# A change to a kernel

A Trainium2 kernel in raw Bass. Each change is traced through the code before it is run; then its result is given, and at the end why.

## The inputs

The reference program's inputs, by name, type and shape:

~~~text
x: float32 [2, 512, 256]
ctx_1024: float32 [2, 1024, 256]
mask_BxS2_if0: int32 [2, 1024]
g_xattn: float32 [4]
g_ffn: float32 [4]
L0_xattn_Wk: float32 [256, 256]
L0_xattn_bk: float32 [256]
L0_xattn_Wv: float32 [256, 256]
L0_xattn_bv: float32 [256]
L0_xattn_Wq: float32 [256, 256]
L0_xattn_bq: float32 [256]
L0_xattn_Woff: float32 [80, 256]
L0_xattn_boff: float32 [80]
L0_xattn_Wo: float32 [256, 256]
L0_xattn_bo: float32 [256]
L0_ffn_rhs: float32 [256, 256]
L1_xattn_Wq: float32 [16, 256, 8]
L1_xattn_Wk: float32 [16, 256, 8]
L1_xattn_Wv: float32 [16, 256, 8]
L1_xattn_Wo: float32 [128, 256]
L1_ffn_Wg: float32 [256, 8]
L1_ffn_bg: float32 [8]
L1_ffn_W1: float32 [8, 256, 1024]
L1_ffn_W2: float32 [8, 1024, 256]
L2_xattn_Wq: float32 [256, 256]
L2_xattn_bq: float32 [256]
L2_xattn_Wk: float32 [256, 256]
L2_xattn_bk: float32 [256]
L2_xattn_Wv: float32 [256, 256]
L2_xattn_bv: float32 [256]
L2_xattn_Wo: float32 [256, 256]
L2_xattn_bo: float32 [256]
L2_ffn_w1_w: float32 [1024, 256]
L2_ffn_w1_s: float32 [1024]
L2_ffn_w2_w: float32 [1024, 256]
L2_ffn_w2_s: float32 [1024]
L2_ffn_h1_w: float32 [1024, 1024]
L2_ffn_h1_s: float32 [1024]
L2_ffn_h2_w: float32 [1024, 1024]
L2_ffn_h2_s: float32 [1024]
L2_ffn_w3_w: float32 [256, 1024]
L2_ffn_w3_s: float32 [256]
L3_xattn_Wq: float32 [256, 32]
L3_xattn_bq: float32 [32]
L3_xattn_Wk: float32 [256, 32]
L3_xattn_bk: float32 [32]
L3_xattn_Wv: float32 [256, 32]
L3_xattn_bv: float32 [32]
L3_xattn_Wo: float32 [32, 256]
L3_xattn_bo: float32 [256]
L3_ffn_W_r: float32 [256, 256]
L3_ffn_W_k: float32 [256, 256]
L3_ffn_W_v: float32 [256, 256]
L3_ffn_mu_r: float32 [256]
L3_ffn_mu_k: float32 [256]
~~~

## The kernel

This version passes the check below. Parts that the changes do not touch are left out, as marked.

~~~python
from contextlib import ExitStack
import concourse.bass as bass
from concourse import mybir
F32 = mybir.dt.float32
BF16 = mybir.dt.bfloat16
F32R = mybir.dt.float32r
I32 = mybir.dt.int32
ALU = mybir.AluOpType
ACT = mybir.ActivationFunctionType
AX = mybir.AxisListType
P = 128
D = 256
DC = D // P
B = 2
S = 512
M = 1024
T = B * S
NT = T // P
QT = S // P
CT = B * M
NCT = CT // P
CH = 512
# ... lines 23 to 27 left out
WIN = 8
# ... lines 29 to 31 left out
ATT = {1: (16, 8, 256 ** -0.5), 2: (16, 16, 0.25), 3: (8, 4, 1.0 / float(32.0 ** 0.5))}
HG = 4
KT = M // P
# ... lines 35 to 48 left out
def keys_and_queries(gi):
    layer = lambda i: next(l for l in ATT if i < GROUP0[l + 1])
# ... lines 51 to 64 left out
CTX_SLOT = 4
# ... lines 66 to 70 left out
PBUFS = 4
# ... lines 72 to 75 left out
def schedule(l):
# ... lines 77 to 79 left out
    for b in range(B - 1):
        first = (b + 1) * batch * KT + CTX_SLOT + 1
# ... lines 82 to 118 left out
E_MOE, F_MOE = 8, 1024
# ... lines 120 to 124 left out
UP_PER_BANK = CH // CAP
MOE_BUFS = 3
F_GLU = 1024
NF = F_GLU // P
GC = F_GLU
UP_FS = GC // (2 * DC * P)
UP_CHUNKS = NF // UP_FS
W3_CHUNKS = NF * D // GC
GLU_HALF = list(range(UP_CHUNKS + 2 * NF))
# ... lines 134 to 140 stand in the diff
    c = GLU_ORDER[n]
    return glu_half(n) * BLOCKS + ((c + 1) * UP_FS if c < UP_CHUNKS else NF + c + 1 - UP_CHUNKS)
def glu_buffer(n):
    return sum(c < W3_FIRST for c in GLU_ORDER[:n]) % 2
def build(nc, io):
    with ExitStack() as ctx:
        def sb(name, shape, dt=F32):
            return ctx.enter_context(nc.sbuf_tensor(name, shape, dt))
        def sem(name):
            return ctx.enter_context(nc.semaphore(name))
        st_bank = [ctx.enter_context(nc.psum_tensor(f"st_bank{i}", [P, 2, CH], F32)) for i in range(2)]
        bank = [st_bank[i // 2][:, i % 2, :] for i in range(4)]
        bank += [ctx.enter_context(nc.psum_tensor(f"bank{i}", [P, CH], F32))[:, :] for i in range(4, 8)]
# ... lines 154 to 158 left out
        x = sb("x", [P, NT, D])
        xn = sb("xn", [P, NT, D])
        xnT = sb("xnT", [P, DC, T])
# ... lines 162 to 167 stand in the diff
        onesb = sb("onesb", [P, P], BF16)
        zero_row = sb("zero_row", [P, D // 2])
        before = sb("before", [P, P], BF16)
        bnst = sb("bnst", [P, NT, 6])
        mv = sb("mv", [P, NT, 2])
        rstd = sb("rstd", [P, NT])
        minus_half = sb("minus_half", [P, NT])
        tgx = sb("tgx", [P, 4])
        tgf = sb("tgf", [P, 4])
        gx = sb("gx", [P, 4])
        gf = sb("gf", [P, 4])
# ... lines 179 to 181 left out
        g_a = [[sb(f"g_a{i}{j}", [P, NF, CH], F32R) for j in range(2)] for i in range(2)]
        g_w = [[sb(f"g_w{i}{j}", [P, GC], F32R) for j in range(2)] for i in range(2)]
        g_w3 = [sb(f"g_w3{j}", [P, NF, D], F32R) for j in range(2)]
        GLU_WORDS = 4 * NF * CH + 4 * GC + 2 * NF * D
        arena_rest = sb("arena_rest", [P, ARENA - GLU_WORDS])
        class Region:
            def __init__(self, at=0):
                self.at = at
            def take(self, shape, dt=F32):
                n = 1
                for s in shape:
                    n *= s
                words = n if dt in (F32, I32) else (n + 1) // 2
                ap = arena[:, self.at:self.at + words]
                self.at += words
                assert self.at <= ARENA, self.at
                if dt != F32:
                    ap = ap.bitcast(dt)
                if len(shape) == 2:
                    ap = ap.rearrange("p (a b) -> p a b", a=shape[0])
                elif len(shape) == 3:
                    ap = ap.rearrange("p (a b c) -> p a b c", a=shape[0], b=shape[1])
                elif len(shape) == 4:
                    ap = ap.rearrange("p (a b c d) -> p a b c d", a=shape[0], b=shape[1], c=shape[2])
                return ap
        w = {}
        for l in ATT:
            e = ATT[l][0] * ATT[l][1]
            w[l] = dict(
                q=sb(f"wq{l}", [P, DC, e]), o=sb(f"wo{l}", [min(e, P), (e + P - 1) // P, D]),
                bq=sb(f"bq{l}", [min(e, P), (e + P - 1) // P]) if l > 1 else None,
                bo=sb(f"bo{l}", [1, D]) if l > 1 else None)
        vaug = {l: sb(f"vaug{l}", [P, NCT, ATT[l][0], ATT[l][1] + 1]) for l in ATT}
        wo0 = sb("wo0", [P, DC, D])
        bo0 = sb("bo0", [1, D])
        chain_dve, chain_act, chain_pool = sem("chain_dve"), sem("chain_act"), sem("chain_pool")
# ... lines 218 to 221 left out
        kv0_mm, kv0_evac, kv0_ready = sem("kv0_mm"), sem("kv0_evac"), sem("kv0_ready")
        table_written = [sem(f"table_written{i}") for i in range(4)]
# ... lines 224 to 230 stand in the diff
        gen_ld, gen_used, gen_chain = sem("gen_ld"), sem("gen_used"), sem("gen_chain")
        ctxn_ready, ctxT_mm, ctxT_ready = sem("ctxn_ready"), sem("ctxT_mm"), sem("ctxT_ready")
        out_mm, x_ready = sem("out_mm"), sem("x_ready")
# ... lines 234 to 256 left out
        unit_yT, unit_turn, over_yT, over_turn = (sem(n) for n in ("unit_yT", "unit_turn", "over_yT", "over_turn"))
        unit_st = [sem(f"unit_st{i}") for i in range(2)]
# ... lines 259 to 264 stand in the diff
        stored = sem("stored")
        var_ready, rstd_ready = sem("var_ready"), sem("rstd_ready")
# ... lines 267 to 270 left out
        a_pr = [r.take([CH]) for _ in range(PBUFS)]
        a_ph = [[r.take([CH], BF16) for _ in range(3)] for _ in range(PBUFS)]
        l0_from = r.at
        w0kv_at = r.at
        a_w0kv = r.take([DC, 2 * D])
        a_bkv = r.take([2 * D])
        w0q_at = r.at
# ... lines 278 to 282 left out
        kv0_at = r.at
# ... lines 284 to 293 left out
        a_cov, a_gpos, a_gwrap = r.take([4]), r.take([WIN]), r.take([WIN])
        ctx0 = xn
        end_l0 = r.at
# ... lines 297 to 304 left out
        assert HK * WIN <= DC * (D + HK)
        a_gW = Region(kv0_at).take([HK, WIN])
        gwin = xnT[:, :, :].rearrange("p c t -> p (c t)").rearrange("p (j e) -> p j e", j=WIN)
        a_mask = a_prod[0]
        a_iref = a_W[:, 0].rearrange("p a j -> p (a j)").bitcast(I32)
        a_ref = a_W[:, 1].rearrange("p a j -> p (a j)")
# ... lines 311 to 316 stand in the diff
        prob = [r.take([HG, S]) for _ in range(3)]
# ... lines 318 to 320 left out
        pvs = xnT[:, 1, CH:2 * CH]
        rsum = r.take([QT, HG])
        qf = [r.take([CH]) for _ in range(2)]
        qr = [r.take([CH]) for _ in range(2)]
        qph = [[r.take([CH], BF16) for _ in range(3)] for _ in range(2)]
        after_att = r.at
# ... lines 327 to 341 left out
        over_n, over_end = sums[0][:, E_MOE:], sums[3][:, E_MOE:]
# ... lines 343 to 348 stand in the diff
        assert r.at <= after_att
        r = Region(GLU_WORDS)
        assert r.at >= after_att
        g_raw = [r.take([GC]) for _ in range(GLU_RAW)]
        gsc = r.take([4, NF])
        gs3 = r.take([D])
        g_tmp = [r.take([CH]) for _ in range(2)]
        g_silu = [r.take([CH]) for _ in range(2)]
# ... lines 357 to 367 left out
        assert r.at <= kv0_at + 4 * 2 * D
        i8xq, i8xT = r.take([NT, D], BF16), r.take([DC, T], BF16)
        i8xr, i8xsc, i8sc_bc = r.take([NT]), r.take([NT]), r.take([D])
        assert r.at <= kv0_at + 4 * 2 * D + NT * D
# ... lines 372 to 377 left out
            def link(self, ins):
                self.n += 1
                ins.then_inc(self.s, 1)
                self.eng.wait_ge(self.s, self.n)
# ... lines 382 to 384 left out
        def _(sp):
            def ld(dst, src, s):
                sp.dma_start(dst, src).then_inc(s, 16)
# ... lines 388 to 439 left out
            sp.wait_ge(flag_ready, 1)
# ... lines 441 to 497 left out
            def moe_loads():
                sp.wait_ge(x_ready, 3 * NT)
# ... lines 500 to 526 left out
                sp.sem_inc(units_done, 1)
            def glu_chunk_load(n):
                sp.dma_start(g_raw[n % GLU_RAW], io["glu_w"][GLU_ORDER[n]]).then_inc(glu_raw[n % GLU_RAW], 16)
            def glu_first_loads():
                sp.wait_ge(x_ready, 4 * NT)
# ... lines 532 to 536 left out
            def glu_loads():
                for n in range(GLU_RAW, len(GLU_ORDER)):
                    sp.wait_ge(glu_split, n - GLU_RAW + 1)
                    glu_chunk_load(n)
            def mix_loads():
                sp.wait_ge(x_ready, 7 * NT)
# ... lines 543 to 546 left out
            sp.wait_ge(x_ready, 2 * NT)
# ... lines 548 to 558 left out
            for t in range(NT):
                sp.wait_ge(x_ready, 8 * NT - NT + t + 1)
# ... lines 561 to 563 left out
        def _(pool):
# ... lines 565 to 569 left out
            pool.memset(onesf[:], 1.0).then_inc(consts_ready, 1)
# ... lines 571 to 612 left out
            def shift_rows(l):
                for g in range(NGROUPS[l]):
                    gi = GROUP0[l] + g
                    if g == 0:
                        pool.wait_ge(x_ready, 2 * l * NT)
# ... lines 618 to 643 left out
        def _(act):
            ch = Chain(act, chain_act)
            def ln_evac(stage):
                for i in range(4):
                    c, h = i % 2, i // 2
                    act.wait_ge(xnT_mm, LN_AT[stage] * 4 + i + 1)
                    act.activation(xnT[:, c, h * CH:(h + 1) * CH], bank[i], ACT.Copy).then_inc(xnT_ready, 1)
            def ctx_evac(l, width):
                n, ec = min(P, width), max(1, width // P)
                for i in range(2 * ec):
                    c, h = i % ec, i // ec
                    act.wait_ge(ctxT_mm, CTX_BANKS0[l] + i + 1)
                    act.activation(xnT[0:n, c, h * CH:(h + 1) * CH], bank[i][0:n, :], ACT.Copy).then_inc(ctxT_ready, 1)
            def kv0_store(t):
                b, i = t // KT, t % KT
                act.wait_ge(kv0_ready, t + 1)
                src = a_kv0[t % 4]
                act.dma_start(kv_table[b, BACK + i * P:BACK + (i + 1) * P, :], src).then_inc(table_written[t % 4], 16)
                if i < QT:
                    n = min(P, ROWS - (BACK + M + i * P))
                    act.dma_start(kv_table[b, BACK + M + i * P:BACK + M + i * P + n, :], src[0:n]).then_inc(table_written[t % 4], 16)
                if i == KT - 1:
                    act.dma_start(kv_table[b, 0:BACK, :], src[P - BACK:P]).then_inc(table_written[t % 4], 16)
# ... lines 667 to 675 left out
            def row_weights(t):
                act.wait_ge(dist_ready, t + 1)
                act.activation(a_W[:, t], a_W[:, t], ACT.Relu, bias=onesf[:, 0:1]).then_inc(w_ready, 1)
# ... lines 679 to 681 left out
            for c in range(DC):
                for h in range(2):
                    act.wait_ge(qT0_mm, 2 * c + h + 1)
                    act.activation(a_qT0[:, c, h * CH:(h + 1) * CH], bank[QT_BANKS[2 * c + h]], ACT.Identity, bias=a_bq0T[:, c:c + 1]).then_inc(qT0_ready, 1)
# ... lines 686 to 701 left out
            def store_parts(k):
                l, n, c, q = chunk_of(k)
                act.wait_ge(prepk_lo, k + 1)
                for i in range(3):
                    act.dma_start(kparts[l][i, c * P:c * P + n, q * CH:(q + 1) * CH], a_ph[k % PBUFS][i][0:n]).then_inc(prep_st[k % PBUFS], 16)
            def prepare(k):
# ... lines 708 to 713 left out
                src, dst = bank[2 + k % 2][0:n, :], a_ph[k % PBUFS][0][0:n]
# ... lines 715 to 739 left out
            def i8_evac():
# ... lines 741 to 745 left out
                for i in range(4):
                    c, h = i % 2, i // 2
                    act.wait_ge(i8_tr, DC + i + 1)
                    act.activation(i8xT[:, c, h * CH:(h + 1) * CH], bank[i][:, 0:CH // 2].bitcast(BF16), ACT.Copy).then_inc(i8_qT, 1)
            i8_evac()
            def q_store(l, k):
# ... lines 752 to 754 left out
                for i in range(3):
                    act.dma_start(qparts[l][i, c * P:c * P + n, q * CH:(q + 1) * CH], qph[k % 2][i][0:n]).then_inc(qp_st[k % 2], 16)
            def attention(l):
# ... lines 758 to 774 left out
                for step in schedule(l):
# ... lines 776 to 795 left out
                    elif step[0] == "heads":
                        _, (b, c), place = step
                        act.wait_ge(ctxT_mm, CTX_BANKS0[l] + b * EC[l] + c + 1)
                        act.activation(xnT[0:n, c, b * CH:(b + 1) * CH], bank[TURN_BANKS[place % 3]][0:n, :], ACT.Copy).then_inc(ctxT_ready, 1)
# ... lines 800 to 805 left out
            def hidden(n, up, ready, down):
                for i in range(ups):
                    act.wait_ge(up, n * ups + i + 1)
                    if n >= 2 and i == 0:
# ... lines 810 to 817 stand in the diff
                for j in range(OVER):
# ... lines 819 to 822 left out
            act.wait_ge(glu_ld, 16 * 5)
            for a in range(2 * BLOCKS):
                layer, f = a // NF % 3, a % NF
                act.wait_ge(glu_mm, a + 1)
                if a >= 2:
                    act.wait_ge(act_split, a - 1)
                if layer == 0:
                    ins = act.activation(g_silu[a % 2], bank[f % 2], ACT.Silu, scale=gsc[:, 0, f:f + 1])
                else:
                    ins = act.activation(g_tmp[a % 2], bank[4 + f % 2], ACT.Gelu, scale=gsc[:, 1 + layer, f:f + 1])
                ins.then_inc(glu_act, 1)
# ... lines 834 to 836 left out
            for i in range(B * DC):
                h, c = i // DC, i % DC
                act.wait_ge(rk_mm, i + 1)
                act.activation(kact[:, c, h * CH:(h + 1) * CH], bank[i], ACT.Relu).then_inc(rk_act, 1)
# ... lines 841 to 844 left out
        def _(pe):
            def transposes(src, dst_sem, base, width, ready, ready0):
# ... lines 847 to 854 left out
            def project_out(stage, wmat, width, bias, l):
                n, ec = min(P, width), max(1, width // P)
                for t in range(NT):
                    if t % QT == 0:
                        pe.wait_ge(ctxT_ready, CTX_BANKS0[l] + (t // QT + 1) * ec)
                    if t >= 2:
                        pe.wait_ge(x_ready, stage * NT + t - 1)
# ... lines 862 to 866 left out
                    ins.then_inc(out_mm, 1)
            def kv0_products(first, last):
                for t in range(first, last):
# ... lines 870 to 873 left out
                    for c in range(DC):
                        ins = pe.matmul(bank[4 + t % 2], ctxT[:, c, t * P:(t + 1) * P], a_w0kv[:, c, :], start=(c == 0), stop=(c == DC - 1))
# ... lines 876 to 882 left out
            for c in range(DC):
                for h in range(2):
                    for i in range(DC):
                        ins = pe.matmul(bank[QT_BANKS[2 * c + h]], a_w0q[:, i, c * P:(c + 1) * P], xnT[:, i, h * CH:(h + 1) * CH], start=(i == 0), stop=(i == DC - 1))
# ... lines 887 to 894 left out
            for t in range(NT):
                o = q0_bank(t)
                for i in range(DC):
# ... lines 898 to 906 stand in the diff
                l, n, c, q = chunk_of(k)
                if k >= 2:
                    pe.wait_ge(prepk_rest, k - 1)
                for i in range(DC):
                    ins = pe.matmul(bank[2 + k % 2][0:n, :], a_wkv[l][:, i, c * P:c * P + n], ctxT[:, i, q * CH:(q + 1) * CH], start=(i == 0), stop=(i == DC - 1))
                ins.then_inc(prepk_mm, 1)
                for l in ATT:
# ... lines 914 to 917 left out
                    for i in range(DC):
                        ins = pe.matmul(o, ctxT[:, i, k * P:(k + 1) * P], a_wkv[l][:, i, EW[l]:2 * EW[l]], start=(i == 0), stop=(i == DC - 1 and l == 1))
                    if l > 1:
                        ins = pe.matmul(o, onesf[0:1, :], a_bv[l][0:1, 0:EW[l]], start=False, stop=True)
# ... lines 922 to 932 left out
            pe.wait_ge(x_ready, NT)
# ... lines 934 to 944 left out
            for t in range(NT):
                if t % QT == 0:
                    pe.wait_ge(i8_qT, DC + 1 + (t // QT + 1) * DC)
                if t >= 2:
                    pe.wait_ge(x_ready, NT + t - 1)
                for c in range(DC):
                    ins = pe.matmul(bank[4 + t % 2][:, 0:D], i8xT[:, c, t * P:(t + 1) * P], i8wT[:, c, :], start=(c == 0), stop=(c == DC - 1))
                ins.then_inc(out_mm, 1)
            def attention(l):
# ... lines 954 to 1026 left out
                def output(which, place):
# ... lines 1028 to 1030 left out
                    for j in range(2):
# ... lines 1032 to 1037 left out
                        ins.then_inc(out_mm, 1)
# ... lines 1039 to 1075 left out
            pe.matmul(bank[5][:, 0:NT * E_MOE], onesf[:], mskd.rearrange("p t e -> p (t e)"), start=True, stop=True).then_inc(den_mm, 1)
# ... lines 1077 to 1128 left out
            over = pe.value_load(over_i[0:1, OVER:OVER + 1], min_val=0, max_val=1)
            with pe.If(over):
                pe.wait_ge(unit_y, E_MOE)
                for j in range(OVER):
                    pe.wait_ge(over_w, 48 * (j + 1))
                    unit_transposes(j, unit_in[:, 0], over_tr, over_xT)
# ... lines 1135 to 1187 stand in the diff
            pe.wait_ge(fin_ld, 16 * 5)
            for i in range(B * DC):
# ... lines 1190 to 1192 left out
                for k in range(DC):
                    ins = pe.matmul(bank[i], mwk[:, k, c * P:(c + 1) * P], xk[:, k, h * CH:(h + 1) * CH], start=(k == 0), stop=(k == DC - 1))
# ... lines 1195 to 1210 left out
        def _(dve):
            ch = Chain(dve, chain_dve)
            def statistics(stage, t):
                dve.wait_ge(x_ready, (stage - 1) * NT + t + 1)
                return dve.bn_stats(bnst[:, t, :], x[:, t, :])
            def normalise(stage):
                if stage:
                    ch.link(statistics(stage, NT - 1))
                else:
                    dve.wait_ge(ld_x, 16)
                    for t in range(NT):
                        ins = dve.bn_stats(bnst[:, t, :], x[:, t, :])
                    ch.link(ins)
                for t in range(NT):
                    ins = dve.bn_aggr(mv[:, t, :], bnst[:, t, :])
                ins.then_inc(var_ready, 1)
                dve.wait_ge(var_ready, stage + 1)
                dve.wait_ge(rstd_ready, stage + 1)
                for t in range(NT):
                    dve.tensor_scalar(xn[:, t, :], x[:, t, :], mv[:, t, 0:1], rstd[:, t:t + 1], ALU.subtract, ALU.mult).then_inc(xn_ready, 1)
            def add_out(stage, tg, banks=4):
                for t in range(NT):
                    dve.wait_ge(out_mm, OUT_AT[stage] * NT + t + 1)
                    dve.scalar_tensor_tensor(x[:, t, :], bank[banks + t % 2][:, 0:D], tg, x[:, t, :], ALU.mult, ALU.add).then_inc(x_ready, 1)
# ... lines 1235 to 1250 left out
            tt = a_t.rearrange("p t k -> p (t k)")
# ... lines 1252 to 1260 left out
            for b, h in halves:
                ins = dve.tensor_scalar(tt[:, h], u[:, h], a_rlen[:, b:b + 1], MAGIC, ALU.mult, ALU.add)
            ch.link(ins)
            for b, h in halves:
                ins = dve.tensor_scalar(tt[:, h], tt[:, h], -MAGIC, a_msum[:, b:b + 1], ALU.add, ALU.mult)
            ch.link(ins)
            ch.link(dve.tensor_tensor(u, u, tt, ALU.subtract))
            for b, h in halves:
                ins = dve.tensor_scalar(tt[:, h], u[:, h], a_msum[:, b:b + 1], 0.0, ALU.mult, ALU.is_lt)
            ch.link(ins)
            for b, h in halves:
                ins = dve.scalar_tensor_tensor(u[:, h], tt[:, h], a_msum[:, b:b + 1], u[:, h], ALU.mult, ALU.add)
# ... lines 1273 to 1278 left out
            ch.link(dve.tensor_scalar(tt, tt, float(BACK), None, ALU.add))
            ch.link(dve.tensor_scalar(a_wrap, tt, float(M // 2), float(-M), ALU.is_ge, ALU.mult))
# ... lines 1281 to 1288 stand in the diff
                dve.scalar_tensor_tensor(W, W, -1.0, W, ALU.mult, ALU.min).then_inc(dist_ready, 1)
            def scores0(prod, S_out):
                return dve.tensor_reduce(S_out.rearrange("p h j -> p j h"), prod.rearrange("p j (h d) -> p j h d", h=H0), AX.X, ALU.add)
# ... lines 1292 to 1297 left out
            def rest(k):
# ... lines 1299 to 1302 left out
                src, dst, hi = bank[2 + k % 2][0:n, :], a_pr[k % PBUFS][0:n], a_ph[k % PBUFS][0][0:n]
                if l == 1:
                    ins = dve.tensor_tensor(dst, src, hi, ALU.subtract)
                else:
                    ins = dve.scalar_tensor_tensor(dst, src, a_bk[l][0:n, c:c + 1], hi, ALU.add, ALU.subtract)
                ins.then_inc(prepk_rest, 1)
            def kv0_rows(first, last):
                for t in range(first, last):
# ... lines 1311 to 1318 left out
            for t in range(NT):
# ... lines 1320 to 1325 left out
                ch.link(dve.tensor_reduce(a_sc[:, t, :], a_tmp, AX.X, ALU.add))
                kv0_rows(min(NCT, KT + 2 + 2 * t), min(NCT, KT + 4 + 2 * t))
                if t >= REST_LAG:
# ... lines 1329 to 1335 stand in the diff
            gen_links = [0]
            def general(loop0, use):
                with dve.If(uncovered):
                    for i in range(4):
                        dve.wait_ge(table_written[i], 16 * table_dmas(NCT - 4 + i))
                    if loop0 == 0:
                        dve.sem_inc(gen_used, 1)
                    for t in range(NT):
                        def link(ins):
                            gen_links[0] += 1
                            ins.then_inc(gen_chain, 1)
                            dve.wait_ge(gen_chain, gen_links[0])
                        link(dve.tensor_copy(a_gpos, a_pos[:, t, :]))
                        first = gen_links[0]
                        with dve.Fori(1, M // WIN) as s:
                            done = [0]
                            def step(ins):
                                done[0] += 1
                                ins.then_inc(gen_chain, 1)
                                dve.wait_ge(gen_chain, (s - 1) * GEN_LINKS + (first + done[0]))
# ... lines 1356 to 1388 left out
            def sum_rows(t):
                dve.wait_ge(prod_ready, NT + t + 1)
                dve.tensor_reduce(ctx0[:, t, :], a_prod[t % 2].rearrange("p j e -> p e j"), AX.X, ALU.add).then_inc(prodV_used, 1)
            dve.wait_ge(kv0_mm, NCT)
            def window_weights(t):
# ... lines 1394 to 1398 left out
                dve.tensor_reduce(a_A[t % 3], a_tmp.rearrange("p (h k) j -> p h j k", h=H0), AX.X, ALU.add).then_inc(attw_ready, 1)
# ... lines 1400 to 1412 left out
            dve.sem_inc(ctxn_ready, NT)
# ... lines 1414 to 1437 left out
            for t in range(NT):
                dve.wait_ge(out_mm, OUT_AT[1] * NT + t + 1)
                ch.link(dve.scalar_tensor_tensor(xn[:, t, :], bank[4 + t % 2][:, 0:D], i8xsc[:, t:t + 1], i8sc_bc, ALU.mult, ALU.mult))
                dve.scalar_tensor_tensor(x[:, t, :], xn[:, t, :], tgf[:, 0:1], x[:, t, :], ALU.mult, ALU.add).then_inc(x_ready, 1)
                if t:
                    statistics(2, t - 1)
            def attention(l):
                H, dh, _ = ATT[l]
                n = min(P, EW[l])
                def split_queries(first, last):
                    for k in range(QCH0[l] + first, QCH0[l] + last):
                        dve.wait_ge(qp_evac, k + 1)
                        hi, mid, lo = qph[k % 2]
                        ch.link(dve.tensor_tensor(qr[k % 2][0:n], qf[k % 2][0:n], hi[0:n], ALU.subtract))
                        ch.link(dve.tensor_copy(mid[0:n], qr[k % 2][0:n]))
                        dve.tensor_tensor(lo[0:n], qr[k % 2][0:n], mid[0:n], ALU.subtract).then_inc(qp_split, 1)
# ... lines 1454 to 1457 left out
                def reduce_half(uu, place):
# ... lines 1459 to 1464 left out
                    dve.tensor_reduce(mxh[gi % 2][:, col, hf:hf + 1], bank[TURN_BANKS[place % 3]], AX.X, ALU.max).then_inc(max_red, 1)
                    if uu % HALVES == HALVES - 1:
# ... lines 1467 to 1469 left out
                        dve.tensor_reduce(mxg[gi % 2], mxh[gi % 2], AX.X, ALU.max).then_inc(max_fin, 1)
# ... lines 1471 to 1485 left out
                for step in schedule(l):
# ... lines 1487 to 1494 left out
                    elif step[0] == "out":
                        _, (b, i), place = step
                        t = b * QT + 2 * i
                        dve.wait_ge(out_mm, OUT_AT[2 * l] * NT + t + 2)
                        dve.scalar_tensor_tensor(x[:, t:t + 2, :], bank[TURN_BANKS[place % 3]].rearrange("p (j d) -> p j d", j=2), tgx[:, l:l + 1],
                                                 x[:, t:t + 2, :], ALU.mult, ALU.add).then_inc(x_ready, 2)
# ... lines 1501 to 1534 left out
            for i in range(3):
                src = sums[i][:, E_MOE - 2 ** i:2 * E_MOE - 2 ** i]
# ... lines 1537 to 1554 left out
            ch.link(dve.tensor_reduce(gate_tok, gate, AX.X, ALU.add))
            dve.tensor_scalar(gate_tok, gate_tok, float(T), tgf[:, 1:2], ALU.mult, ALU.mult).then_inc(gate_ready, 1)
            for j in range(OVER):
                ins = dve.tensor_scalar(over_cmp[:, j], over_end, j + 0.5, None, ALU.is_lt)
            ch.link(ins)
            ch.link(dve.tensor_reduce(over_f[:, 0:OVER], over_cmp, AX.X, ALU.add))
            ch.link(dve.tensor_scalar(over_f[:, 0:OVER], over_f[:, 0:OVER], float(E_MOE - 1), None, ALU.min))
            ch.link(dve.tensor_scalar(over_f[:, OVER:OVER + 1], over_end[:, E_MOE - 1:E_MOE], 0.5, None, ALU.is_gt))
# ... lines 1563 to 1571 left out
                    dve.wait_ge(turn, n - 1)
                dve.tensor_copy(unit_outT[n % 2], bank[4 + n % 2][:, 0:DC * CAP].rearrange("p (c s) -> p c s", c=DC)).then_inc(yT, 1)
# ... lines 1574 to 1579 stand in the diff
                    if e - 1 >= 2:
                        dve.wait_ge(unit_st[(e - 1) % 2], 16 * ((e - 1) // 2))
                    copy_out(e - 1, unit_out[(e - 1) % 2], unit_turn, unit_y)
                if e + 1 < E_MOE:
# ... lines 1584 to 1589 stand in the diff
                for i in range(2):
                    dve.wait_ge(unit_st[i], 16 * E_MOE // 2)
                for j in range(OVER):
                    copy_in(j, over_tr, over_xT, over_up)
                    copy_returned(j, over_down, over_yT, over_turn)
# ... lines 1595 to 1600 stand in the diff
                if t:
# ... lines 1602 to 1608 stand in the diff
            def split_tokens(h):
# ... lines 1610 to 1619 stand in the diff
                else:
                    hi, lo = (v[:] for v in g_w[glu_buffer(n)])
# ... lines 1622 to 1628 stand in the diff
                    dve.wait_ge(out_mm, OUT_AT[5] * NT + t + 1)
                    ch.link(dve.tensor_tensor(xn[:, t, :], bank[6 + t % 2][:, 0:D], gs3, ALU.mult))
# ... lines 1631 to 1657 stand in the diff
            dve.wait_ge(fin_ld, 16 * 5)
            ch.link(dve.tensor_scalar(mom, mmu, -1.0, 1.0, ALU.mult, ALU.add))
            dve.wait_ge(xnT_ready, (LN_AT[7] + 1) * 4)
            for i, dst in ((1, xk), (0, xr)):
                for b in range(B):
                    lo, hi = b * S, (b + 1) * S
                    for c in range(DC):
                        ch.link(dve.tensor_scalar(dst[:, c, lo:hi], xnT[:, c, lo:hi], mmu[:, i, c:c + 1], None, ALU.mult))
                        dve.scalar_tensor_tensor(dst[:, c, lo + 1:hi], xnT[:, c, lo:hi - 1], mom[:, i, c:c + 1], dst[:, c, lo + 1:hi],
                                                 ALU.mult, ALU.add).then_inc(mix_ready, 1)
            for i in range(B * DC):
                h, c = i // DC, i % DC
                dve.wait_ge(rk_act, i + 1)
                ka = kact[:, c, h * CH:(h + 1) * CH]
                dve.tensor_tensor(ka, ka, ka, ALU.mult).then_inc(rk_sq, 1)
            for t in range(NT):
# ... lines 1674 to 1678 left out
                dve.scalar_tensor_tensor(x[:, t, :], rv[:, t, :], tgf[:, 3:4], x[:, t, :], ALU.mult, ALU.add).then_inc(x_ready, 1)
def kernel(**inputs):
# ... lines 1681 to 1687 left out
    cols = lambda v: v.reshape(-1, min(P, v.size)).T
    up = _np.stack([a["L2_ffn_w1_w"].T, a["L2_ffn_w2_w"].T]).reshape(2, DC, P, UP_CHUNKS, UP_FS * P).transpose(3, 2, 0, 1, 4)
    hidden = [a[f"L2_ffn_h{i}_w"].T.reshape(NF, P, NF, P).transpose(2, 1, 0, 3) for i in (1, 2)]
    last = a["L2_ffn_w3_w"].T.reshape(W3_CHUNKS, NF // W3_CHUNKS, P, D).transpose(0, 2, 1, 3)
# ... lines 1692 to 1710 left out
    io, feed = {}, {}
    for name, v in arrays.items():
        feed[f"in_{name}"] = _np.ascontiguousarray(v)
        io[name] = nc.dram_tensor(f"in_{name}", feed[f"in_{name}"].shape, _mybir.dt.from_np(feed[f"in_{name}"].dtype), kind="ExternalInput").ap()
# ... lines 1715 to 1718 left out
~~~

## The check

Each version is built for the chip and then run in the instruction-level simulator with its race detector on. The run must end, and the outputs must be finite and agree with the reference within bounds. A version can fail by a data race, a semaphore race, a deadlock, NaN or inf, wrong values, a read of memory that it has not written, or a refusal by the build. The simulator fills memory that was never written with NaN and refuses most reads of bytes that still belong to an earlier tile.

## Change 1, to the kernel above

~~~diff
--- before.py
+++ after.py
@@ -134,7 +134,12 @@
 W3_FIRST = len(GLU_HALF)
 GLU_ORDER = GLU_HALF[:-NF] + [W3_FIRST + i for i in range(W3_CHUNKS)] + GLU_HALF[-NF:] + GLU_HALF
 GLU_RAW = 3
+GLU_CHUNKS = W3_FIRST + W3_CHUNKS
+SCAN_EACH = -(-GLU_CHUNKS // E_MOE)
+BF16_REST = 0xFFFF
 BLOCKS = 3 * NF
+def raw_loads(n):
+    return len(range(n % GLU_RAW, GLU_CHUNKS, GLU_RAW)) + n // GLU_RAW + 1
 def glu_half(n):
     return int(n >= len(GLU_HALF) + W3_CHUNKS)
 def glu_blocks(n):
@@ -162,6 +167,8 @@
         with nc.sbuf_tensor("ctxT", [P, DC, CT], F32) as ctxT:
             pass
         g_x = [sb(f"g_x{i}", [P, DC, T], F32R) for i in range(2)]
+        scan_buf = [ctxT[:, i // 2, i % 2 * GC:(i % 2 + 1) * GC] for i in range(GLU_RAW)]
+        scan_bits = ctxT[:, 1, GC:2 * GC].bitcast(I32)
         ident = sb("ident", [P, P])
         identb = sb("identb", [P, P], BF16)
         onesf = sb("onesf", [P, P])
@@ -224,7 +231,7 @@
         xn_ready, xnT_mm, xnT_ready = sem("xn_ready"), sem("xnT_mm"), sem("xnT_ready")
         qT0_mm, qT0_ready, q0_mm, q0_ready, off_mm = (sem(n) for n in ("qT0_mm", "qT0_ready", "q0_mm", "q0_ready", "off_mm"))
         dist_ready, w_ready = sem("dist_ready"), sem("w_ready")
-        cov_ready, cov_mm, flag_ready = sem("cov_ready"), sem("cov_mm"), sem("flag_ready")
+        sum_ready, sum_mm, flag_ready = sem("sum_ready"), sem("sum_mm"), sem("flag_ready")
         win_ld = [sem(f"win_ld{i}") for i in range(NWIN)]
         prod_ready, prodK_used, prodV_used = (sem(n) for n in ("prod_ready", "prodK_used", "prodV_used"))
         sub0_ready, exp0_ready, attw_ready = sem("sub0_ready"), sem("exp0_ready"), sem("attw_ready")
@@ -259,6 +266,7 @@
         over_w, over_tr, over_xT, over_up, over_hid, over_down, over_y, over_st = (sem(n) for n in (
             "over_w", "over_tr", "over_xT", "over_up", "over_hid", "over_down", "over_y", "over_st"))
         glu_raw = [sem(f"glu_raw{i}") for i in range(GLU_RAW)]
+        scan_done, tokens_split = sem("scan_done"), sem("tokens_split")
         glu_ld, glu_split, glu_mm, glu_act, act_split = (sem(n) for n in ("glu_ld", "glu_split", "glu_mm", "glu_act", "act_split"))
         fin_ld, mix_ready, rk_mm, rk_act, rk_sq, fv_mm, rv_ready = (sem(n) for n in (
             "fin_ld", "mix_ready", "rk_mm", "rk_act", "rk_sq", "fv_mm", "rv_ready"))
@@ -311,6 +319,7 @@
         a_ipos = a_W[:, 2].rearrange("p a j -> p (a j)")[:, 0:NT * WIN + NT].bitcast(I32)
         a_wrap = a_W[:, 3].rearrange("p a j -> p (a j)")
         flag_i = sb("flag_i", [1, 1], I32)
+        low_flags = sb("low_flags", [1, 2], I32)
         r = Region()
         Kc = [r.take([HG, M], BF16) for _ in range(3)]
         Qc = [r.take([HG, S], BF16) for _ in range(3)]
@@ -343,6 +352,7 @@
         assert E_MOE == 2 ** 3
         onehot_b = r.take([NT, E_MOE], BF16)
         limits = r.take([OVER, E_MOE])
+        low_sum = r.take([1])
         over_cmp, over_f = r.take([OVER, E_MOE]), r.take([OVER + 1])
         slot_i = r.take([NT], I32)
         over_i = r.take([OVER + 1], I32)
@@ -810,8 +820,15 @@
                         act.wait_ge(down, n - 1)
                     act.activation(hid[n % 2][:, i * UP_PER_BANK:(i + 1) * UP_PER_BANK, :],
                                    bank[i % 4][:, 0:UP_PER_BANK * CAP].rearrange("p (f s) -> p f s", s=CAP), ACT.Relu).then_inc(ready, 1)
+            def scan_loads(first, last):
+                for n in range(first, min(last, GLU_CHUNKS)):
+                    if n >= GLU_RAW:
+                        act.wait_ge(scan_done, n - GLU_RAW + 1)
+                    act.dma_start(scan_buf[n % GLU_RAW], io["glu_w"][n]).then_inc(glu_raw[n % GLU_RAW], 16)
+            scan_loads(0, GLU_RAW)
             for e in range(E_MOE):
                 hidden(e, unit_up, unit_hid, unit_down)
+                scan_loads(GLU_RAW + e * SCAN_EACH, GLU_RAW + (e + 1) * SCAN_EACH)
             act.wait_ge(over_ready, 1)
             over = act.value_load(over_i[0:1, OVER:OVER + 1], min_val=0, max_val=1)
             with act.If(over):
@@ -898,9 +915,9 @@
                     ins = pe.matmul(o, xnT[:, i, t * P:(t + 1) * P], a_w0q[:, i, :], start=(i == 0), stop=(i == DC - 1))
                 ins.then_inc(q0_mm, 1)
             kv0_products(KT, NCT)
-            pe.wait_ge(cov_ready, 1)
+            pe.wait_ge(sum_ready, 1)
             pe.wait_ge(kv0_ready, NCT)
-            pe.matmul(bank[4][0:1, 0:1], onesf[:, 0:1], a_cov[:, 0:1], start=True, stop=True).then_inc(cov_mm, 1)
+            pe.matmul(bank[4][0:1, 0:1], onesf[:, 0:1], a_cov[:, 0:1], start=True, stop=True).then_inc(sum_mm, 1)
             pe.wait_ge(ld_prep, 16 * 7)
             pe.wait_ge(q0_ready, NT)
             for k in range(KCHUNKS):
@@ -1135,53 +1152,65 @@
                     unit_up_products(j, 0, over_up, over_hid, over_xT)
                     unit_down_products(j, 0, over_hid, over_down, over_yT)
                     unit_turn_back(j, over_yT, over_turn, over_y)
+            pe.wait_ge(sum_ready, 2)
+            pe.matmul(bank[6][0:1, 0:1], onesf[:, 0:1], low_sum, start=True, stop=True).then_inc(sum_mm, 1)
+            pe.wait_ge(flag_ready, 3)
             ln_transposes(4)
             attention(2)
             ln_transposes(5)
             pe.wait_ge(xnT_ready, (LN_AT[5] + 1) * 4)
-            def split_products(out, stationary, moving, first, last):
-                for i, (a, b) in enumerate(((0, 0), (0, 1), (1, 0))):
-                    ins = pe.matmul(out, stationary[a], moving[b], start=(first and i == 0), stop=(last and i == 2))
-                return ins
-            for n, c in enumerate(GLU_ORDER):
-                if c >= W3_FIRST:
-                    continue
-                h = glu_half(n)
-                pe.wait_ge(glu_split, n + 1)
-                wbuf = g_w[glu_buffer(n)]
-                if c < UP_CHUNKS:
-                    for i in range(UP_FS):
-                        f = c * UP_FS + i
-                        a = h * BLOCKS + f
-                        if a >= 2:
-                            pe.wait_ge(act_split, a - 1)
-                        for j in range(2):
-                            for k in range(DC):
-                                at = (j * DC + k) * UP_FS * P + i * P
-                                ins = split_products(bank[2 * j + f % 2], [v[:, at:at + P] for v in wbuf], [v[:, k, h * CH:(h + 1) * CH] for v in g_x],
-                                                     k == 0, k == DC - 1)
+            def gated_unit(low_weights):
+                def split_products(out, weights, tokens, weights_stay, first, last):
+                    pairs = [(0, 0), (0, 1)] + [(1, 0)] * low_weights
+                    for i, (a, b) in enumerate(pairs):
+                        stationary, moving = (weights[a], tokens[b]) if weights_stay else (tokens[b], weights[a])
+                        ins = pe.matmul(out, stationary, moving, start=(first and i == 0), stop=(last and i == len(pairs) - 1))
+                    return ins
+                for n, c in enumerate(GLU_ORDER):
+                    if c >= W3_FIRST:
+                        continue
+                    h = glu_half(n)
+                    pe.wait_ge(glu_split, n + 1)
+                    wbuf = g_w[glu_buffer(n)]
+                    if c < UP_CHUNKS:
+                        pe.wait_ge(tokens_split, (h + 1) * DC)
+                        for i in range(UP_FS):
+                            f = c * UP_FS + i
+                            a = h * BLOCKS + f
+                            if a >= 2:
+                                pe.wait_ge(act_split, a - 1)
+                            for j in range(2):
+                                for k in range(DC):
+                                    at = (j * DC + k) * UP_FS * P + i * P
+                                    ins = split_products(bank[2 * j + f % 2], [v[:, at:at + P] for v in wbuf], [v[:, k, h * CH:(h + 1) * CH] for v in g_x], True,
+                                                         k == 0, k == DC - 1)
+                            ins.then_inc(glu_mm, 1)
+                    else:
+                        layer, f = 1 + (c - UP_CHUNKS) // NF, (c - UP_CHUNKS) % NF
+                        a = h * BLOCKS + layer * NF + f
+                        src = g_a[(layer - 1) % 2]
+                        pe.wait_ge(glu_act, a - 1)
+                        for j in range(NF):
+                            if f == 0:
+                                pe.wait_ge(act_split, a - NF + j + 1)
+                            ins = split_products(bank[4 + f % 2], [v[:, j * P:(j + 1) * P] for v in wbuf], [v[:, j, :] for v in src], True, j == 0, j == NF - 1)
                         ins.then_inc(glu_mm, 1)
-                else:
-                    layer, f = 1 + (c - UP_CHUNKS) // NF, (c - UP_CHUNKS) % NF
-                    a = h * BLOCKS + layer * NF + f
-                    src = g_a[(layer - 1) % 2]
-                    pe.wait_ge(glu_act, a - 1)
-                    for j in range(NF):
-                        if f == 0:
-                            pe.wait_ge(act_split, a - NF + j + 1)
-                        ins = split_products(bank[4 + f % 2], [v[:, j * P:(j + 1) * P] for v in wbuf], [v[:, j, :] for v in src], j == 0, j == NF - 1)
-                    ins.then_inc(glu_mm, 1)
-                if c == len(GLU_HALF) - 1:
-                    if h == 0:
-                        pe.wait_ge(glu_split, GLU_ORDER.index(W3_FIRST + W3_CHUNKS - 1) + 1)
-                    pe.wait_ge(act_split, (h + 1) * BLOCKS)
-                    for q in range(QT):
-                        t = h * QT + q
-                        if t >= 2:
-                            pe.wait_ge(x_ready, 5 * NT + t - 1)
-                        for j in range(NF):
-                            ins = split_products(bank[6 + t % 2][:, 0:D], [v[:, j, q * P:(q + 1) * P] for v in g_a[0]], [v[:, j, :] for v in g_w3], j == 0, j == NF - 1)
-                        ins.then_inc(out_mm, 1)
+                    if c == len(GLU_HALF) - 1:
+                        if h == 0:
+                            pe.wait_ge(glu_split, GLU_ORDER.index(W3_FIRST + W3_CHUNKS - 1) + 1)
+                        pe.wait_ge(act_split, (h + 1) * BLOCKS)
+                        for q in range(QT):
+                            t = h * QT + q
+                            if t >= 2:
+                                pe.wait_ge(x_ready, 5 * NT + t - 1)
+                            for j in range(NF):
+                                ins = split_products(bank[6 + t % 2][:, 0:D], [v[:, j, :] for v in g_w3], [v[:, j, q * P:(q + 1) * P] for v in g_a[0]], False, j == 0, j == NF - 1)
+                            ins.then_inc(out_mm, 1)
+            low, no_low = (pe.value_load(low_flags[0:1, i:i + 1], min_val=0, max_val=1) for i in range(2))
+            with pe.If(no_low):
+                gated_unit(False)
+            with pe.If(low):
+                gated_unit(True)
             ln_transposes(6)
             attention(3)
             ln_transposes(7)
@@ -1281,8 +1310,8 @@
             ch.link(dve.tensor_tensor(tt, tt, a_wrap, ALU.add))
             ch.link(dve.tensor_scalar(a_wrap, tt, 0.0, None, ALU.is_ge))
             ch.link(dve.scalar_tensor_tensor(tt, tt, float(WIN - 1), a_wrap, ALU.is_le, ALU.mult))
-            dve.tensor_reduce(a_cov[:, 0:1], tt, AX.X, ALU.add).then_inc(cov_ready, 1)
-            dve.wait_ge(cov_ready, 1)
+            dve.tensor_reduce(a_cov[:, 0:1], tt, AX.X, ALU.add).then_inc(sum_ready, 1)
+            dve.wait_ge(sum_ready, 1)
             def row_weights(t):
                 W = a_W[:, t]
                 ch.link(dve.tensor_tensor(W, bc(a_u[:, t, :].unsqueeze(2), [P, HK, WIN]), bc(a_pos[:, t, :].unsqueeze(1), [P, HK, WIN]), ALU.subtract))
@@ -1329,7 +1358,7 @@
                     rest(t - REST_LAG)
                 if t + 2 < NT:
                     row_weights(t + 2)
-            dve.wait_ge(cov_mm, 1)
+            dve.wait_ge(sum_mm, 1)
             dve.tensor_scalar(flag_i[:], bank[4][0:1, 0:1], float(P * NT * HK) - 0.5, None, ALU.is_lt).then_inc(flag_ready, 1)
             dve.wait_ge(flag_ready, 1)
             uncovered = dve.value_load(flag_i[0:1, 0:1], min_val=0, max_val=1)
@@ -1574,6 +1603,14 @@
             def copy_out(n, out, turn, y):
                 dve.wait_ge(turn, n + 1)
                 dve.tensor_copy(out[0:SUB], bank[7][0:SUB].rearrange("p (i d) -> p i d", i=2)).then_inc(y, 1)
+            def scan(n):
+                dve.wait_ge(glu_raw[n % GLU_RAW], 16 * (n // GLU_RAW + 1))
+                chunk = scan_buf[n % GLU_RAW].bitcast(I32)
+                if n == 0:
+                    dve.tensor_copy(scan_bits, chunk).then_inc(scan_done, 1)
+                else:
+                    dve.wait_ge(scan_done, n)
+                    dve.tensor_tensor(scan_bits, scan_bits, chunk, ALU.bitwise_or).then_inc(scan_done, 1)
             copy_in(0, unit_tr, unit_xT, unit_up)
             for e in range(E_MOE + 1):
                 if e:
@@ -1584,6 +1621,8 @@
                     copy_in(e + 1, unit_tr, unit_xT, unit_up)
                 if e < E_MOE:
                     copy_returned(e, unit_down, unit_yT, unit_turn)
+                    for n in range(e * SCAN_EACH, min((e + 1) * SCAN_EACH, GLU_CHUNKS)):
+                        scan(n)
             dve.wait_ge(over_ready, 1)
             over = dve.value_load(over_i[0:1, OVER:OVER + 1], min_val=0, max_val=1)
             with dve.If(over):
@@ -1595,6 +1634,12 @@
                     if j:
                         dve.wait_ge(over_st, 16 * j)
                     copy_out(j, unit_out[0], over_turn, over_y)
+            dve.wait_ge(scan_done, GLU_CHUNKS)
+            ch.link(dve.tensor_scalar(scan_bits, scan_bits, BF16_REST, None, ALU.bitwise_and))
+            dve.tensor_reduce(low_sum, scan_bits, AX.X, ALU.max).then_inc(sum_ready, 1)
+            dve.wait_ge(sum_mm, 2)
+            dve.tensor_scalar(low_flags[:, 0:1], bank[6][0:1, 0:1], 0.5, None, ALU.is_gt).then_inc(flag_ready, 1)
+            dve.tensor_scalar(low_flags[:, 1:2], bank[6][0:1, 0:1], 0.5, None, ALU.is_lt).then_inc(flag_ready, 1)
             for t in range(NT):
                 dve.wait_ge(gathered[t // QT], 16 * QT)
                 dve.scalar_tensor_tensor(x[:, t, :], xn[:, t, :], gate_tok[:, t:t + 1], x[:, t, :], ALU.mult, ALU.add).then_inc(x_ready, 1)
@@ -1602,7 +1647,6 @@
                     statistics(4, t - 1)
             normalise(4)
             attention(2)
-            normalise(5)
             def split(src, hi, lo):
                 ch.link(dve.tensor_copy(hi, src))
                 return dve.tensor_tensor(lo, src, hi.bitcast(F32), ALU.subtract)
@@ -1610,10 +1654,10 @@
                 dve.wait_ge(xnT_ready, LN_AT[5] * 4 + 2 * (h + 1))
                 cols = slice(h * CH, (h + 1) * CH)
                 for c in range(DC):
-                    split(xnT[:, c, cols], *(v[:, c, cols] for v in g_x))
-            def split_weights(n):
+                    split(xnT[:, c, cols], *(v[:, c, cols] for v in g_x)).then_inc(tokens_split, 1)
+            def split_weights(n, low_weights):
                 c = GLU_ORDER[n]
-                dve.wait_ge(glu_raw[n % GLU_RAW], 16 * (n // GLU_RAW + 1))
+                dve.wait_ge(glu_raw[n % GLU_RAW], 16 * raw_loads(n))
                 if c >= W3_FIRST:
                     rows3 = slice((c - W3_FIRST) * NF // W3_CHUNKS, (c - W3_FIRST + 1) * NF // W3_CHUNKS)
                     hi, lo = (v[:, rows3].rearrange("p f d -> p (f d)") for v in g_w3)
@@ -1622,7 +1666,10 @@
                     before = [i for i in range(n) if GLU_ORDER[i] < W3_FIRST]
                     if len(before) >= 2:
                         dve.wait_ge(glu_mm, glu_blocks(before[-2]))
-                split(g_raw[n % GLU_RAW], hi, lo).then_inc(glu_split, 1)
+                if low_weights:
+                    split(g_raw[n % GLU_RAW], hi, lo).then_inc(glu_split, 1)
+                else:
+                    dve.tensor_copy(hi, g_raw[n % GLU_RAW]).then_inc(glu_split, 1)
             def add_glu(h):
                 for q in range(QT):
                     t = h * QT + q
@@ -1631,27 +1678,39 @@
                     dve.scalar_tensor_tensor(x[:, t, :], xn[:, t, :], tgf[:, 2:3], x[:, t, :], ALU.mult, ALU.add).then_inc(x_ready, 1)
                     if t:
                         statistics(6, t - 1)
-            split_tokens(0)
-            split_weights(0)
-            split_weights(1)
-            split_tokens(1)
-            dve.wait_ge(glu_ld, 16 * 5)
-            a = 0
-            for n, c in enumerate(GLU_ORDER):
-                if c < W3_FIRST:
-                    for _ in range(UP_FS if c < UP_CHUNKS else 1):
-                        layer, f = a // NF % 3, a % NF
-                        dve.wait_ge(glu_act, a + 1)
-                        if layer == 0:
-                            if a >= 2:
-                                dve.wait_ge(act_split, a - 1)
-                            ch.link(dve.scalar_tensor_tensor(g_tmp[a % 2], bank[2 + f % 2], gsc[:, 1, f:f + 1], g_silu[a % 2], ALU.mult, ALU.mult))
-                        split(g_tmp[a % 2], *(v[:, f, :] for v in g_a[layer % 2])).then_inc(act_split, 1)
-                        a += 1
-                if n + 2 < len(GLU_ORDER):
-                    split_weights(n + 2)
-                if c == len(GLU_HALF) - 1:
-                    add_glu(glu_half(n))
+            def gated_unit(low_weights):
+                split_weights(0, low_weights)
+                split_weights(1, low_weights)
+                normalise(5)
+                split_tokens(0)
+                split_tokens(1)
+                dve.wait_ge(glu_ld, 16 * 5)
+                a = 0
+                for n, c in enumerate(GLU_ORDER):
+                    if c < W3_FIRST:
+                        for _ in range(UP_FS if c < UP_CHUNKS else 1):
+                            layer, f = a // NF % 3, a % NF
+                            dve.wait_ge(glu_act, a + 1)
+                            if layer == 0:
+                                if a >= 2:
+                                    dve.wait_ge(act_split, a - 1)
+                                ch.link(dve.scalar_tensor_tensor(g_tmp[a % 2], bank[2 + f % 2], gsc[:, 1, f:f + 1], g_silu[a % 2], ALU.mult, ALU.mult))
+                            split(g_tmp[a % 2], *(v[:, f, :] for v in g_a[layer % 2])).then_inc(act_split, 1)
+                            a += 1
+                    if n + 2 < len(GLU_ORDER):
+                        split_weights(n + 2, low_weights)
+                    if c == len(GLU_HALF) - 1:
+                        add_glu(glu_half(n))
+            links = ch.n
+            low, no_low = (dve.value_load(low_flags[0:1, i:i + 1], min_val=0, max_val=1) for i in range(2))
+            with dve.If(no_low):
+                gated_unit(False)
+                dve.sem_inc(chain_dve, len(GLU_ORDER))
+            links_without = ch.n
+            ch.n = links
+            with dve.If(low):
+                gated_unit(True)
+            assert ch.n == links_without + len(GLU_ORDER)
             normalise(6)
             attention(3)
             normalise(7)
~~~

### Trace

1. Hunks in order.
 - Constants: `GLU_CHUNKS`, `SCAN_EACH`, `BF16_REST`, `raw_loads`.
 - `scan_buf` (three) and `scan_bits`, as views of `ctxT`.
 - `cov_*` renamed to `sum_*`; new semaphores `scan_done` and `tokens_split`.
 - `low_flags` [1,2] I32; `low_sum`, one arena word.
 - ACT: `scan_loads` before the MoE units and after each.
 - PE: a sum matmul into `bank[6]`, a wait on `flag_ready` 3, and the gated unit emitted twice under `If`.
 - DVE: `scan`, the flag computation, `normalise(5)` moved into `gated_unit`, the `split_weights` count changed, low parts optional, `chain_dve` topped up.

2. Numbers. GC=1024, NF=8, DC=2, so UP_FS=2, UP_CHUNKS=4, W3_CHUNKS=2. `GLU_HALF` has 20 entries, W3_FIRST=20, GLU_CHUNKS=22, SCAN_EACH=3. `GLU_ORDER` has 12+2+8+20=42 entries with indices 0 to 21, so `io["glu_w"][n]` for n<22 covers the chunks already used.

3. Scan memory. `ctxT` is [P,2,2048] F32. The slots are (0, 0:1024), (0, 1024:2048) and (1, 0:1024); `scan_bits` is (1, 1024:2048). The four are disjoint. `ctxT` and the two `g_x` share bytes: 16 KiB against 2×8 KiB.
 Can the first load meet a late PE read of `ctxT`? The printed reads (`kv0_products`, the key and value products) precede PE's `attention(1)`. ACT issues `scan_loads(0, GLU_RAW)` after its own `attention(1)`, where it waits on PE's `ctxT_mm`. The Trainium skill's TensorE page has matmuls start and complete in program order, so those reads are over.
 At the other end, `split_tokens` writes `g_x` on DVE after DVE itself waited for every scan load and finished the reduction. No overlap remains.

4. Scan pacing.
 - Loads 0, 1, 2 go out at once, each to its own slot and semaphore. `scan(0)` waits `glu_raw[0]`≥16, copies, and sets `scan_done`=1. `scan(1)` waits `scan_done` 1, then ORs.
 - Load 3 waits `scan_done` 1, so slot 0 has been read; `scan(3)` waits 32 on `glu_raw[0]`.
 - Load 21 waits `scan_done` 19, which is `scan(18)`, the previous user of slot 0; `scan(21)` waits 16·8=128.
 One DMA at a time is outstanding on each semaphore.

5. Could ACT and DVE block each other? After `hidden(0)` ACT wants `scan_done` 1..3. DVE does scans 0..2 after `copy_returned(0)`, which needs PE's down product, fed by `hidden(0)`; that has been issued. At e=1 DVE needs `hidden(1)`, which ACT reaches once scans 0..2 are done; loads 3..5 are already out. At e=6 ACT issues load 21 after `scan_done` 19; DVE scans 18..20 after `copy_returned(6)`, fed by `hidden(6)`, with loads 18..20 issued at e=5. At e=7 only `scan(21)` is left. No cycle.

6. `glu_raw` is now incremented from two queues. Could SP's first `g_raw` loads mix with scan loads? `glu_first_loads` waits `x_ready` 4·NT. The fourth group of those increments comes from the MoE add, printed after `dve.wait_ge(scan_done, GLU_CHUNKS)`, and every scan waited for its load. So all scan increments precede.
 Counts: slot 0 has 8 scan loads, slots 1 and 2 have 7 each. `raw_loads(0)`=9, `raw_loads(1)`=8, `raw_loads(3)`=10, `raw_loads(41)`=7+13+1=21; each matches.

7. Operands and values. `bitwise_or` and `bitwise_and` on I32 SBUF views pass raw bits. The first `tensor_copy` is I32 to I32: does a pass through fp32 harm it? A bf16-valued weight read as an integer is a multiple of 65536 with at most 15 significant bits, hence exact. For other weights a rounding could only drop the lowest bits of chunk 0. The max after the mask is at most 65535, exact in fp32. `low_sum` is [P,1] F32, the same form as `a_cov[:, 0:1]` in the matmul. The masked write is linked before the reduce reads it.

8. `bank[6]`. PE writes it after `sum_ready` 2, which DVE raises after its own `If(over)` and all copies out of MoE banks. DVE reads it after `sum_mm` 2. PE continues into `ln_transposes(4)` only at `flag_ready` 3, after both flag reads. The hidden-layer reads printed on ACT are of `bank[i % 4]`. No other engine is seen in bank 6 then. The earlier thresholds of 1 on `sum_ready`, `sum_mm` and `flag_ready` are met by the first increments, which precede the new ones.

9. `low_flags`. PE loads it after `flag_ready` 3. DVE's `value_load` has no such wait beside it: can it read early? Between lie the MoE adds, `normalise(4)` and `attention(2)`, with `ch.link` waits on later DVE instructions. The Trainium skill's PSUM page gives VectorE a strict FIFO queue. Besides that, PE passes `flag_ready` 3 before `attention(2)`, whose `out_mm` DVE waits for in the "out" steps. That cross-engine path settles it.

10. `split_weights(0)` and `(1)` now run before `normalise(5)`, losing the shelter of `split_tokens(0)`'s `xnT_ready` wait. `g_w` starts at arena word 4·8·512=16384, over attention scratch: Kc 6144 + Qc 3072 + prob 6144 = 15360 words, then `rsum`, `qf`, `qr`, `qph`. Could something of `attention(2)` still read there? DVE's last "out" step waits for the last `out_mm` of the stage, and PE reaches that product only after query parts and probabilities fed its matmuls. The exact waits on `qp_st` stand in left-out lines. On the printed dataflow every such user is upstream of the last output. `low_sum` was consumed before `sum_mm` 2. `before` is shorter than 2 for n=0,1, so no PE wait is needed.

11. `normalise(5)` inside the branch still feeds PE's unconditional `ln_transposes(5)` and ACT's evacuation. Exactly one branch runs: the sum is 0 or at least 1, so `is_gt` and `is_lt` 0.5 are complementary, and both engines read the same words.
 PE's old reliance on `glu_split` 1 for the first token half is replaced by `tokens_split` 2, then 4 for h=1; `split_tokens` gives 2 per half. Without this wait PE would read `g_x` early; with it the order holds.

12. Products. With `low_weights` False the pairs are (0,0), (0,1): weight high with token high and low; a zero weight-low part contributes nothing. With True, (1,0) is added, as before. For w3 the operands are swapped so tokens stay stationary: `(tokens[b], weights[a])`, shapes [P,128] and [P,256] as before. start and stop follow `len(pairs)`. The unwritten `lo` halves of `g_w` and `g_w3` are never read when False: pair index a=1 does not occur.

13. `chain_dve`. The False branch drops one `ch.link` per `split_weights` call, 42 calls. `sem_inc(chain_dve, len(GLU_ORDER))` adds 42, and `assert ch.n == links_without + len(GLU_ORDER)` agrees. Every earlier chain increment was awaited in `link`, so the sequencer's addition races with none. `ch.n = links` restarts the second body correctly. `glu_split`, `glu_mm`, `out_mm`, `act_split` and `x_ready` counts are equal in both bodies, so ACT and SP need no branch.

14. Weighing. Space grows by a few words of arena and SBUF; the totals cannot be formed, nor the semaphore count. No fault was found. The riskiest access is the earlier write of `g_w` over attention scratch, closed by the `dve.wait_ge(out_mm, ...)` in the "out" step; next is the shared `glu_raw`, closed by each scan's wait for its load and SP's wait for `x_ready` 4·NT. The forecast is that the version passes.

Verdict before the run: it passes the check (chance of passing: 80 in 100).

### Result

The version passed the check.

## Why change 1 passed

A near version failed with a data race:

~~~text
RaceCondition: Single-core race (core 0)
READ(g_x0) without proper synchronization with prior op WRITE(g_x0) which is DVE instruction #1069, but this READ is only synchronized with DVE instructions through #1068.
Prior Instruction I-13610 : DVE TensorCopy wait:S[xnT_ready]>=18 out=[dt.float32r@g_x0_set:[[2048, 128], [1, 512]]] in=[dt.float32@xnT_set:[[2048, 128], [1, 512]]]  update:S[chain_dve]++1
[cut]
~~~

From that version to this one:

~~~diff
--- before.py
+++ after.py
@@ -267,5 +267,5 @@
             "over_w", "over_tr", "over_xT", "over_up", "over_hid", "over_down", "over_y", "over_st"))
         glu_raw = [sem(f"glu_raw{i}") for i in range(GLU_RAW)]
-        scan_done = sem("scan_done")
+        scan_done, tokens_split = sem("scan_done"), sem("tokens_split")
         glu_ld, glu_split, glu_mm, glu_act, act_split = (sem(n) for n in ("glu_ld", "glu_split", "glu_mm", "glu_act", "act_split"))
         fin_ld, mix_ready, rk_mm, rk_act, rk_sq, fv_mm, rv_ready = (sem(n) for n in (
@@ -1174,4 +1174,5 @@
                     wbuf = g_w[glu_buffer(n)]
                     if c < UP_CHUNKS:
+                        pe.wait_ge(tokens_split, (h + 1) * DC)
                         for i in range(UP_FS):
                             f = c * UP_FS + i
@@ -1654,5 +1655,5 @@
                 cols = slice(h * CH, (h + 1) * CH)
                 for c in range(DC):
-                    split(xnT[:, c, cols], *(v[:, c, cols] for v in g_x))
+                    split(xnT[:, c, cols], *(v[:, c, cols] for v in g_x)).then_inc(tokens_split, 1)
             def split_weights(n, low_weights):
                 c = GLU_ORDER[n]
~~~

The easiest break is the order of `g_x` writes against PE's first gated products. Before the change, DVE ran `split_tokens(0)` ahead of `split_weights(0)`, so PE's `pe.wait_ge(glu_split, n + 1)` also covered the first token half. Now both first weight splits come before `normalise(5)` and `split_tokens`, so `glu_split` counts 1 and 2, for which PE's first two chunks wait, say nothing about `g_x`. PE's wait for all of `ln_transposes(5)`'s evacuation covers `xnT`, the source, not the split copy.

The line that keeps it right is `pe.wait_ge(tokens_split, (h + 1) * DC)`. Each `split` raises `tokens_split` from its low part, which is issued only after `ch.link` has waited for the high copy. Two increments therefore cover both chunks of half 0, and four cover half 1.

The near version lacks only that semaphore, its increment and its wait. Its message, as far as printed, gives a read of `g_x0` without naming the reader, against DVE TensorCopy I-13610, waiting `xnT_ready` >= 18; outside DVE, only PE's gated products read `g_x` in the printed code. That is the `LN_AT[5] * 4 + 2` wait of half 0, and the copy's only update is on `chain_dve`, which no printed PE line waits on. The read was synchronized only through #1068, one short of #1069. The rule comes from the message and the code: a cross-engine read needs a wait that the writer's completion reaches.

The trace in hindsight. Step 11 decided it: it names the lost reliance on `glu_split` and the `tokens_split` wait that replaces it. The counts recompute: 42 chunk visits, `raw_loads` of 9, 8, 10 and 21, and a chain top-up of 42.

Step 10 rested on left-out lines for the `qp_st` waits and on dataflow. Step 3 rested on the left-out place of ACT's `attention(1)` call, step 8 on bank users partly left out, and step 14 on space and semaphore totals it could not form. The pass settles these for the build and for the paths that the simulator ran. Step 7's question about rounding in an equal-dtype copy was not run on the chip.

To carry over. When a reorder moves one producer's signal ahead of another producer's writes on the same engine, check each consumer that relied on that signal for both, and find the wait that now covers the second set of bytes.
